# A change to a kernel

A Trainium2 kernel in Tile. Each change is traced through the code before it is run; then its result is given, and at the end why.

## The inputs

From the reference program:

~~~python
kernel_name = 'mk_gps_d1_gnn_r16_367c94'
~~~

The reference program's inputs, by name, type and shape:

~~~text
x: float32 [6250, 256]
src: int32 [100000]
dst: int32 [100000]
edge_weight: float32 [100000]
L0_gnn_W: float32 [256, 256]
L0_gnn_b: float32 [256]
L0_gnn_gamma: float32 [256]
L0_gnn_beta: float32 [256]
L0_mix_Wq: float32 [256, 256]
L0_mix_Wkv: float32 [512, 256]
L0_mix_Wproj: float32 [256, 256]
L0_mix_bproj: float32 [256]
L0_ffn_gate_w: float32 [256, 16]
L0_ffn_gate_b: float32 [16]
L0_ffn_w1: float32 [16, 256, 512]
L0_ffn_b1: float32 [16, 512]
L0_ffn_w2: float32 [16, 512, 256]
L0_ffn_b2: float32 [16, 256]
L0_ffn_gamma: float32 [256]
L0_ffn_beta: float32 [256]
~~~

## The kernel

This version passes the check below. Parts that the changes do not touch are left out, as marked.

~~~python
from contextlib import ExitStack
import concourse.bass as bass
import concourse.tile as tile
from concourse import mybir
from concourse._compat import with_exitstack
from concourse.bass import IndirectOffsetOnAxis
from concourse.masks import make_identity
F32 = mybir.dt.float32
BF = mybir.dt.bfloat16
I32 = mybir.dt.int32
I16 = mybir.dt.int16
AF = mybir.ActivationFunctionType
OP = mybir.AluOpType
AX = mybir.AxisListType
P = 128
N = 6250
D = 256
NT = (N + P - 1) // P
NFULL = N // P
GRP = 4
NG = (NT + GRP - 1) // GRP
HEAD = 32
EPS = 1e-5
E_ALL = 100000
EP = 125
EC = E_ALL // EP
BLK = 256
NB = (E_ALL + NT * (BLK - 1)) // BLK
NCOL = NB * BLK // P
DEGC = 8
NE = 16
F = 512
FJ = F // P
KB = (2 * N + NE * (BLK - 1)) // BLK
# ... lines 35 to 42 stand in the diff
    def bcast(ap, n):
        return bass.AP(tensor=ap.tensor, offset=ap.offset, ap=[[0, P], [1, n]])
    keep = ctx.enter_context(tc.tile_pool(name="keep", bufs=1))
    dram = ctx.enter_context(tc.tile_pool(name="dram", bufs=1, space=bass.MemoryType.DRAM))
    hs = dram.tile([N, D], F32, name="hs")
    slots = dram.tile([P * NCOL, 3], I32, name="slots")
    xslots = dram.tile([KB * BLK, D], F32, name="xslots")
    yslots = dram.tile([KB * BLK, D], F32, name="yslots")
    ident = keep.tile([P, P], F32, name="ident")
    make_identity(nc, ident)
    iota_row = keep.tile([P, P], F32, name="iota_row")
    nc.gpsimd.iota(iota_row, pattern=[[1, P]], base=0, channel_multiplier=0,
                   allow_small_or_imprecise_dtypes=True)
    iota_p = keep.tile([P, 1], F32, name="iota_p")
    nc.gpsimd.iota(iota_p, pattern=[[0, 1]], base=0, channel_multiplier=1,
                   allow_small_or_imprecise_dtypes=True)
    ones = keep.tile([P, P], F32, name="ones")
    v.memset(ones, 1.0)
    before = keep.tile([P, P], F32, name="before")
    v.tensor_scalar(before, iota_row, iota_p, None, op0=OP.is_gt)
    eps_t = keep.tile([P, 1], F32, name="eps_t")
    v.memset(eps_t, EPS)
    heads = keep.tile([P, P], F32, name="heads")
# ... lines 66 to 68 left out
    dinv = keep.tile([P, NT], F32, name="dinv")
    tile_off = keep.tile([P, NB], I32, name="tile_off")
    mv1 = keep.tile([P, NT, 2], F32, name="mv1")
    v.memset(mv1, 1.0)
    rs1 = keep.tile([P, NT], F32, name="rs1")
    logits = keep.tile([P, NT, NE], F32, name="logits")
    v.memset(logits, 0.0)
    w12 = keep.tile([P, NT, 2], F32, name="w12")
    slot_i = keep.tile([P, NT, 2], I32, name="slot_i")
    wrow_i = keep.tile([P, KB], I32, name="wrow_i")
    last = keep.tile([P, 2, D], F32, name="last")
    X = keep.tile([P, NT, D], F32, name="X")
    AGG = keep.tile([P, NT, D], F32, name="AGG")
    v.memset(AGG[:, NFULL, :], 0.0)
    def stats(pool, mv, src_tile):
        r = src_tile.shape[0]
        st = pool.tile([P, 6], F32, name="bnst", bufs=4)
        v.bn_stats(st[:r], src_tile)
        v.bn_aggr(mv, st[:r])
    def inv_std(pool, rs, var):
        sd = pool.tile([P, rs.shape[1]], F32, name="sd", bufs=2)
        p = rs.shape[0]
        nc.scalar.activation(sd[:p], var, AF.Sqrt, bias=eps_t[:p], scale=1.0)
# ... lines 92 to 133 stand in the diff
    packf = pack.bitcast(F32)
    addr = epool.tile([EP, EC], I32, name="addr")
    with tc.tile_pool(name="sort", bufs=1) as sp, \
            tc.tile_pool(name="sort_ps", bufs=1, space=bass.MemoryType.PSUM) as sps:
        dst_i = sp.tile([EP, EC], I32, name="dst_i")
        src_i = sp.tile([EP, EC], I32, name="src_i")
        ew_t = sp.tile([EP, EC], F32, name="ew_t")
        nc.sync.dma_start(dst_i, dst.rearrange("(p c) -> p c", p=EP))
        nc.scalar.dma_start(src_i, src.rearrange("(p c) -> p c", p=EP))
        nc.scalar.dma_start(ew_t, ew.rearrange("(p c) -> p c", p=EP))
        empty = sp.tile([P, NCOL * 3], I32, name="empty")
        v.memset(empty, 0)
        nc.sync.dma_start(slots.rearrange("(p c) w -> p (c w)", p=P), empty)
        zero = empty.bitcast(F32)[:, :8 * D].rearrange("p (q c) -> p q c", q=8)
        for s in range(0, KB * BLK, 8 * P):
            nc.scalar.dma_start(xslots[s:s + 8 * P, :].rearrange("(p q) c -> p q c", q=8), zero)
        nc.scalar.dma_start(last[:, 0, :], bcast(f_gamma, D))
        nc.scalar.dma_start(last[:, 1, :], bcast(f_beta, D))
        for t0 in range(0, NFULL, 8):
            nc.sync.dma_start(X[:, t0:t0 + 8, :],
                              x[t0 * P:(t0 + 8) * P, :].rearrange("(t p) c -> p t c", p=P))
        nc.sync.dma_start(X[:rows(NFULL), NFULL, :], x[NFULL * P:, :])
        tid_i = sp.tile([EP, EC], I32, name="tid_i")
        v.tensor_scalar(tid_i, dst_i, 7, None, op0=OP.logical_shift_right)
        tid = sp.tile([EP, EC], BF, name="tid")
        v.tensor_copy(tid, tid_i)
        loc_i = sp.tile([EP, EC], I32, name="loc_i")
        v.tensor_scalar(loc_i, dst_i, P - 1, None, op0=OP.bitwise_and)
        v.tensor_copy(pack[:, :, 0], src_i)
        v.tensor_copy(packf[:, :, 1], loc_i)
# ... lines 164 to 170 stand in the diff
        v.tensor_scalar(loc_i, pos_i, P - 1, None, op0=OP.bitwise_and)
        v.tensor_scalar(tid_i, pos_i, 7, None, op0=OP.logical_shift_right)
        v.scalar_tensor_tensor(addr, loc_i, float(NCOL), tid_i, op0=OP.mult, op1=OP.add)
        for c in range(EC):
            s = nc.gpsimd.indirect_dma_start(
                out=slots, out_offset=IndirectOffsetOnAxis(ap=addr[:, c:c + 1], axis=0),
                in_=pack[:, c, :], in_offset=None)
            tc.declare_no_dep(s.ins, group="edges",
                              reason="every edge has a slot of its own")
            tc.add_to_no_dep_group("edges", s.ins)
        deg = sps.tile([P, 64], F32, name="deg")
        for c0 in range(0, EC, DEGC):
            loc = sp.tile([EP, DEGC, P], F32, name="loc", bufs=2)
            v.tensor_tensor(loc, packf[:, c0:c0 + DEGC, 1:2].to_broadcast([EP, DEGC, P]),
                            iota_row[:EP, None, :].to_broadcast([EP, DEGC, P]), op=OP.is_equal)
            wt = sp.tile([EP, DEGC, NT], F32, name="wt", bufs=2)
# ... lines 187 to 202 left out
    with tc.tile_pool(name="proj", bufs=2) as wp, \
            tc.tile_pool(name="proj_ps", bufs=2, space=bass.MemoryType.PSUM) as ps, \
            tc.tile_pool(name="ctx_ps", bufs=1, space=bass.MemoryType.PSUM) as cps:
        def weight(ap, n, name):
            w = wp.tile([P, 2, n], F32, name=name, bufs=1)
            nc.scalar.dma_start(w, ap.rearrange("(k p) n -> p k n", p=P))
            return w
        w_sb = weight(W, D, "w_sb")
        wq_sb = weight(wqT, D, "wq_sb")
        wkv_sb = weight(wkvT, 2 * D, "wkv_sb")
        vaug = []
        for i in range(2):
            va = wp.tile([P, 2, P + 1], F32, name=f"vaug{i}", bufs=1)
            v.memset(va[:, :, P:], 1.0)
            vaug.append(va)
# ... lines 218 to 231 stand in the diff
                normalise(xn[:r], X[:r, t, :], mv1[:r, t, :], rs1[:r, t:t + 1])
                tp = ps.tile([P, 2, P], F32, name="tp")
                for k in range(2):
                    nc.tensor.transpose(tp[:, k, :r], xn[:r, k * P:(k + 1) * P], ident[:r, :r])
                nc.scalar.copy(xnT[:, :, o:o + r], tp[:, :, :r])
                kv = ps.tile([P, 2 * D], F32, name="kv")
                for k in range(2):
                    nc.tensor.matmul(kv[:r], xnT[:, k, o:o + r], wkv_sb[:, k, :],
                                     start=(k == 0), stop=(k == 1))
                va = vaug[t % 2]
                nc.scalar.copy(va[:r, :, :P], kv[:r, D:].rearrange("p (j e) -> p j e", j=2))
                kf = wp.tile([P, D], F32, name="kf")
                elu1(kf[:r], kv[:r, :D], [P, D], "ke")
                hp = ps.tile([P, 512], F32, name="qh")
# ... lines 246 to 259 left out
                nc.sync.dma_start(hs[t0 * P:t0 * P + n, :].rearrange("(t p) c -> p t c", p=P),
                                  AGG[:, t0:t1, :])
            else:
                for t in range(t0, t1):
                    nc.sync.dma_start(hs[t * P:t * P + rows(t), :], AGG[:rows(t), t, :])
        ctx_bd = wp.tile([P, 2, P], F32, name="ctx_bd", bufs=1)
        sum_bd = wp.tile([P, 2, P], F32, name="sum_bd", bufs=1)
        for j in range(2):
            v.tensor_mul(ctx_bd[:, j, :], ctx_ps[j][:, :P], heads)
            v.tensor_scalar(sum_bd[:, j, :], heads, ctx_ps[j][:, P:P + 1], None, op0=OP.mult)
        for g in range(NG):
            n0, n1 = g * 512, min(N, (g + 1) * 512)
            n = n1 - n0
            for j in range(2):
                num = ps.tile([P, 512], F32, name="kv")
# ... lines 275 to 281 stand in the diff
    edge.close()
    with tc.tile_pool(name="msg", bufs=4) as mp, \
            tc.tile_pool(name="msg_ps", bufs=4, space=bass.MemoryType.PSUM) as ps:
        es = mp.tile([P, NCOL, 3], I32, name="es", bufs=1)
        nc.sync.dma_start(es.rearrange("p c w -> p (c w)"),
                          slots.rearrange("(p c) w -> p (c w)", p=P))
        esf = es.bitcast(F32)
        offs = []
        for k in range(NB):
            if k % 8 == 0:
                n = min(8, NB - k)
                _, offs = nc.values_load_multi_w_load_instructions(
                    tile_off[0:1, k:k + n], engines=[mybir.EngineType.DVE], min_val=0,
                    max_val=(NT - 1) * D,
                    skip_runtime_bounds_check_because="a block's bucket is 0 to NT - 1 by its count")
            part = ps.tile([P, D], F32, name="part")
            for u in range(2):
                c = 2 * k + u
                hrow = mp.tile([P, D], F32, name="hrow", bufs=8)
# ... lines 301 to 303 left out
                hot = mp.tile([P, P], F32, name="hot")
# ... lines 305 to 309 left out
    with tc.tile_pool(name="res", bufs=3) as ep, \
            tc.tile_pool(name="res_ps", bufs=2, space=bass.MemoryType.PSUM) as ps:
        par = ep.tile([P, 4, D], F32, name="par", bufs=1)
        for i, a in enumerate((b, gamma, beta, bproj)):
            nc.scalar.dma_start(par[:, i, :], bcast(a, D))
        gb = ep.tile([P, NE], F32, name="gb", bufs=1)
        nc.scalar.dma_start(gb, bcast(gate_b, NE))
        wproj_sb = ep.tile([P, 2, D], F32, name="wproj_sb", bufs=1)
        nc.scalar.dma_start(wproj_sb, wprojT.rearrange("(k p) n -> p k n", p=P))
        gw = ep.tile([P, 2, NE], F32, name="gw", bufs=1)
        nc.scalar.dma_start(gw, gate_w.rearrange("(k p) n -> p k n", p=P))
        RG = 7
        for t0 in range(0, NT, RG):
            ts_ = range(t0, t0 + RG)
            mv = ep.tile([P, RG, 2], F32, name="mv", bufs=2)
            rs = ep.tile([P, RG], F32, name="rs", bufs=2)
# ... lines 326 to 333 left out
            mv2 = ep.tile([P, RG, 2], F32, name="mv2", bufs=2)
            rs2 = ep.tile([P, RG], F32, name="rs2", bufs=2)
# ... lines 336 to 342 left out
                xn = ep.tile([P, D], F32, name="xn")
# ... lines 344 to 346 left out
                mix = ps.tile([P, D], F32, name="mix")
# ... lines 348 to 360 left out
                tp = ps.tile([P, 2, P], F32, name="tp")
                for k in range(2):
                    nc.tensor.transpose(tp[:, k, :r], AGG[:r, t, k * P:(k + 1) * P], ident[:r, :r])
                yT = ep.tile([P, 2, P], F32, name="yT")
                nc.scalar.copy(yT[:, :, :r], tp[:, :, :r])
                gl = ps.tile([P, NE], F32, name="gl")
# ... lines 367 to 370 left out
    with tc.tile_pool(name="gate", bufs=1) as gp, \
            tc.tile_pool(name="gate_ps", bufs=1, space=bass.MemoryType.PSUM) as gps:
        full = [P, NT, NE]
        ie = iota_row[:, None, :NE].to_broadcast(full)
        key = gp.tile([P, NT, 2], F32, name="key")
        top = gp.tile([P, NT, 2], F32, name="top")
        hit = gp.tile(full, F32, name="top_hit")
# ... lines 378 to 384 left out
                v.scalar_tensor_tensor(logits, hit, -3.0e38, logits, op0=OP.mult, op1=OP.add)
        v.tensor_sub(w12[:, :, 1], top[:, :, 1], top[:, :, 0])
        ex = gp.tile([P, NT], F32, name="ex")
        nc.scalar.activation(ex, w12[:, :, 1], AF.Exp)
        den = gp.tile([P, NT], F32, name="den")
        v.tensor_scalar(den, ex, 1.0, None, op0=OP.add)
        v.reciprocal(w12[:, :, 0], den)
        v.tensor_mul(w12[:, :, 1], ex, w12[:, :, 0])
        tok = gp.tile([P, NT], F32, name="tok")
        nc.gpsimd.iota(tok, pattern=[[P, NT]], base=0, channel_multiplier=1,
                       allow_small_or_imprecise_dtypes=True)
        v.tensor_scalar(tok, tok, float(N), 64.0, op0=OP.is_ge, op1=OP.mult)
        keyb = gp.tile([P, 2 * NT], BF, name="keyb")
        v.tensor_tensor(keyb.rearrange("p (t k) -> p t k", k=2), key,
# ... lines 399 to 405 stand in the diff
            for k in range(2):
                s = nc.gpsimd.indirect_dma_start(
                    out=xslots, out_offset=IndirectOffsetOnAxis(ap=slot_i[:rows(t), t, k:k + 1], axis=0),
                    in_=AGG[:rows(t), t, :], in_offset=None)
                tc.declare_no_dep(s.ins, group="tokens",
                                  reason="every token has slots of its own")
                tc.add_to_no_dep_group("tokens", s.ins)
    with tc.tile_pool(name="ffn", bufs=2) as fp, \
            tc.tile_pool(name="ffn_ps", bufs=2, space=bass.MemoryType.PSUM) as ps:
        for k in range(KB):
            wt = fp.tile([P, WROW], F32, name="wt", bufs=3)
            nc.gpsimd.indirect_dma_start(
                out=wt, out_offset=None, in_=experts,
                in_offset=IndirectOffsetOnAxis(ap=wrow_i[:, k:k + 1], axis=0))
# ... lines 420 to 423 left out
            xs = fp.tile([P, 2, D], F32, name="xs", bufs=3)
            nc.sync.dma_start(xs, xslots[k * BLK:(k + 1) * BLK, :].rearrange("(u p) c -> p u c", p=P))
            tp = ps.tile([P, 2, BLK], F32, name="tp")
# ... lines 427 to 429 left out
            xT = fp.tile([P, 2, BLK], F32, name="xT")
            v.tensor_copy(xT, tp)
            hT = fp.tile([P, FJ, BLK], F32, name="hT")
            for j in range(FJ):
                hp = ps.tile([P, BLK], F32, name="hp")
# ... lines 435 to 440 left out
                yp = ps.tile([P, D], F32, name="yp")
# ... lines 442 to 446 left out
    with tc.tile_pool(name="fin", bufs=3) as fp:
        RG = 7
        for t0 in range(0, NT, RG):
            mv = fp.tile([P, RG, 2], F32, name="mv", bufs=2)
            rs = fp.tile([P, RG], F32, name="rs", bufs=2)
# ... lines 452 to 456 left out
                    part = fp.tile([P, D], F32, name="part", bufs=6)
# ... lines 458 to 477 left out
    w1, b1 = a["L0_ffn_w1"], a["L0_ffn_b1"]
    w2, b2 = a["L0_ffn_w2"], a["L0_ffn_b2"]
    experts = np.concatenate([
        w1.reshape(NE, 2, P, F).transpose(0, 2, 1, 3).reshape(NE, P, 2 * F),
        w2.reshape(NE, FJ, P, D).transpose(0, 2, 1, 3).reshape(NE, P, FJ * D),
        b1.reshape(NE, FJ, P).transpose(0, 2, 1),
        np.broadcast_to(b2[:, None, :], (NE, P, D)),
    ], axis=2).reshape(NE * P, WROW)
# ... lines 486 to 504 left out
~~~

## The check

Each version is built for the chip and then run in the instruction-level simulator with its race detector on. The run must end, and the outputs must be finite and agree with the reference within bounds. A version can fail by a data race, a semaphore race, a deadlock, NaN or inf, wrong values, a read of memory that it has not written, or a refusal by the build. The simulator fills memory that was never written with NaN and refuses most reads of bytes that still belong to an earlier tile. Tile gives a tile its slot at its first write; tiles of one tag take their slots in the order in which the code first writes them, while other ready work may be reordered; a deadlock over slots is found when the kernel is built.

## Change 1, to the kernel above

~~~diff
--- before.py
+++ after.py
@@ -35,8 +35,563 @@
 WROW = 2 * F + FJ * D + FJ + D
 def rows(t):
     return min(P, N - t * P)
+def bucket(nc, pool, psum, key, n_buckets, n_blocks, pos, blk_of, ones, before):
+    v = nc.vector
+    p, n = key.shape
+    cnt = pool.tile([p, n_buckets], F32, name="cnt")
+    one_b = pool.tile([p, n], BF, name="one_b")
+    v.memset(one_b, 1.0)
+    v.memset(pos, 1.0)
+    for t in range(n_buckets):
+        hit = pool.tile([p, n], BF, name="hit", bufs=3)
+        v.tensor_scalar(hit, key, float(t), None, op0=OP.is_equal, op1=OP.add,
+                        accum_out=cnt[:, t:t + 1])
+    tot = psum.tile([p, 64], F32, name="tot")
+    nc.tensor.matmul(tot[:, :n_buckets], ones[:p, :p], cnt, start=True, stop=True)
+    pre = psum.tile([p, 64], F32, name="pre")
+    nc.tensor.matmul(pre[:, :n_buckets], before[:p, :p], cnt, start=True, stop=True)
+    nblk_i = pool.tile([p, n_buckets], I32, name="nblk_i")
+    v.tensor_scalar(nblk_i, tot[:, :n_buckets], float(BLK - 1), None, op0=OP.add)
+    v.tensor_scalar(nblk_i, nblk_i, 8, None, op0=OP.logical_shift_right)
+    nblk = pool.tile([p, n_buckets], F32, name="nblk")
+    v.tensor_copy(nblk, nblk_i)
+    first = pool.tile([p, n_buckets], F32, name="first")
+    v.tensor_tensor_scan(first, ones[:p, :n_buckets], nblk, 0.0, op0=OP.mult, op1=OP.add)
+    v.tensor_sub(first, first, nblk)
+    base = pool.tile([p, n_buckets], F32, name="base")
+    v.scalar_tensor_tensor(base, first, float(BLK), pre[:, :n_buckets], op0=OP.mult, op1=OP.add)
+    for t in range(n_buckets):
+        hit = pool.tile([p, n], BF, name="hit", bufs=3)
+        v.tensor_scalar(hit, key, float(t), None, op0=OP.is_equal)
+        run = pool.tile([p, n], F32, name="run", bufs=2)
+        v.tensor_tensor_scan(run, one_b, hit, base[:, t:t + 1], op0=OP.mult, op1=OP.add)
+        v.copy_predicated(pos, hit.bitcast(I16), run)
+    iota_b = pool.tile([p, n_blocks], F32, name="iota_b")
+    nc.gpsimd.iota(iota_b, pattern=[[1, n_blocks]], base=0, channel_multiplier=0,
+                   allow_small_or_imprecise_dtypes=True)
+    v.memset(blk_of, 0.0)
+    for t in range(1, n_buckets):
+        v.scalar_tensor_tensor(blk_of, iota_b, first[:, t:t + 1], blk_of, op0=OP.is_ge, op1=OP.add)
+CPR = 8
+ER = (E_ALL + CPR * P - 1) // (CPR * P)
+EW = CPR * P
+NCH = (E_ALL + P - 1) // P
+NCA = ER * CPR
+WIN = 128
+HI = WIN // 16
+HB = 168
+PADC = E_ALL - (ER - 1) * EW
+def win_of(c):
+    return max(0, min(NT * P - WIN, (8 * c - 56) // 16 * 16))
+def node_blocks():
+    out, c = [], 0
+    while c < NCH:
+        base, cs = win_of(c), []
+        while c < NCH and win_of(c) + WIN <= base + 2 * P:
+            cs.append(c)
+            c += 1
+        out.append((base, win_of(cs[-1]) + WIN - base, cs))
+    return out
+def load_rows(eng, t, a):
+    n = (ER - 2) * EW
+    eng.dma_start(t[:ER - 2, :], a[:n].rearrange("(p c) -> p c", p=ER - 2))
+    eng.dma_start(t[ER - 2:ER - 1, :], a[n:n + EW].rearrange("(p c) -> p c", p=1))
+    eng.dma_start(t[ER - 1:ER, :PADC], a[n + EW:].rearrange("(p c) -> p c", p=1))
 @with_exitstack
-def gps_layer(ctx: ExitStack, tc: tile.TileContext, x, src, dst, ew, W, b, gamma, beta, wqT, wkvT,
+def gps_layer(ctx: ExitStack, tc: tile.TileContext, x, src, dst, ew, **rest):
+    nc = tc.nc
+    v = nc.vector
+    top = ctx.enter_context(tc.tile_pool(name="top", bufs=1))
+    loc_e = top.tile([ER, EW], F32, name="loc_e")
+    src_e = top.tile([ER, EW], I32, name="src_e")
+    ew_e = top.tile([ER, EW], F32, name="ew_e")
+    flag = top.tile([1, 1], I32, name="flag")
+    with tc.tile_pool(name="chk", bufs=1) as cp, \
+            tc.tile_pool(name="chk_ps", bufs=1, space=bass.MemoryType.PSUM) as cps:
+        dst_e = cp.tile([ER, EW], I32, name="dst_e")
+        v.memset(dst_e[:, PADC:], N - 50)
+        v.memset(ew_e[:, PADC:], 0.0)
+        v.memset(src_e[:, PADC:], 0)
+        load_rows(nc.sync, dst_e, dst)
+        load_rows(nc.scalar, ew_e, ew)
+        load_rows(nc.scalar, src_e, src)
+        lo = cp.tile([ER, CPR + 2], F32, name="lo")
+        nc.gpsimd.iota(lo, pattern=[[16, CPR // 2 + 1], [0, 2]], base=-64, channel_multiplier=8 * CPR,
+                       allow_small_or_imprecise_dtypes=True)
+        v.tensor_scalar(lo, lo, 0.0, float(NT * P - WIN), op0=OP.max, op1=OP.min)
+        v.tensor_tensor(loc_e.rearrange("p (j e) -> p j e", j=CPR),
+                        dst_e.rearrange("p (j e) -> p j e", j=CPR),
+                        lo[:, 1:CPR + 1, None].to_broadcast([ER, CPR, P]), op=OP.subtract)
+        ends = cp.tile([ER, 2], F32, name="ends")
+        v.tensor_reduce(ends[:, 0:1], loc_e, axis=AX.X, op=OP.max)
+        v.tensor_reduce(ends[:, 1:2], loc_e, axis=AX.X, op=OP.min)
+        outside = cp.tile([ER, 2], F32, name="outside")
+        v.tensor_scalar(outside[:, 0:1], ends[:, 0:1], float(WIN), None, op0=OP.is_ge)
+        v.tensor_scalar(outside[:, 1:2], ends[:, 1:2], 0.0, None, op0=OP.is_lt)
+        one = cp.tile([ER, 1], F32, name="one")
+        v.memset(one, 1.0)
+        n_out = cps.tile([1, 2], F32, name="n_out")
+        nc.tensor.matmul(n_out, one, outside, start=True, stop=True)
+        tot = cp.tile([1, 1], F32, name="tot")
+        v.tensor_reduce(tot, n_out, axis=AX.X, op=OP.add)
+        v.tensor_scalar(flag, tot, 0.0, None, op0=OP.is_equal)
+    ok = nc.values_load(flag[0:1, 0:1], min_val=0, max_val=1,
+                        skip_runtime_bounds_check_because="a comparison's result")
+    with tc.If(ok) as cmp:
+        windowed_layer(tc, x, loc_e, src_e, ew_e, **rest)
+    with cmp.Else():
+        general_layer(tc, x, src, dst, ew, **rest)
+@with_exitstack
+def windowed_layer(ctx: ExitStack, tc: tile.TileContext, x, loc_e, src_e, ew_e, W, b, gamma, beta,
+                   wqT, wkvT, wprojT, bproj, gate_w, gate_b, experts, f_gamma, f_beta, out):
+    nc = tc.nc
+    v = nc.vector
+    def bcast(ap, n):
+        return bass.AP(tensor=ap.tensor, offset=ap.offset, ap=[[0, P], [1, n]])
+    keep = ctx.enter_context(tc.tile_pool(name="w_keep", bufs=1))
+    dram = ctx.enter_context(tc.tile_pool(name="w_dram", bufs=1, space=bass.MemoryType.DRAM))
+    hs = dram.tile([N, D], F32, name="w_hs")
+    xslots = dram.tile([KB * BLK, D], F32, name="w_xslots")
+    yslots = dram.tile([KB * BLK, D], F32, name="w_yslots")
+    X = keep.tile([P, NT, D], F32, name="X")
+    for t0 in range(0, NFULL, 8):
+        nc.sync.dma_start(X[:, t0:t0 + 8, :],
+                          x[t0 * P:(t0 + 8) * P, :].rearrange("(t p) c -> p t c", p=P))
+    nc.sync.dma_start(X[:rows(NFULL), NFULL, :], x[NFULL * P:, :])
+    ident = keep.tile([P, P], F32, name="ident")
+    make_identity(nc, ident)
+    iota_row = keep.tile([P, P], F32, name="iota_row")
+    nc.gpsimd.iota(iota_row, pattern=[[1, P]], base=0, channel_multiplier=0,
+                   allow_small_or_imprecise_dtypes=True)
+    iota_p = keep.tile([P, 1], F32, name="iota_p")
+    nc.gpsimd.iota(iota_p, pattern=[[0, 1]], base=0, channel_multiplier=1,
+                   allow_small_or_imprecise_dtypes=True)
+    ones = keep.tile([P, P], F32, name="ones")
+    v.memset(ones, 1.0)
+    before = keep.tile([P, P], F32, name="before")
+    v.tensor_scalar(before, iota_row, iota_p, None, op0=OP.is_gt)
+    zero_b = keep.tile([P, 512], BF, name="zero_b")
+    v.memset(zero_b, 0.0)
+    eps_t = keep.tile([P, 1], F32, name="eps_t")
+    v.memset(eps_t, EPS)
+    heads = keep.tile([P, P], F32, name="heads")
+    v.memset(heads, 0.0)
+    for h in range(P // HEAD):
+        v.memset(heads[h * HEAD:(h + 1) * HEAD, h * HEAD:(h + 1) * HEAD], 1.0)
+    dinv = keep.tile([P, NT], F32, name="dinv")
+    rsd = keep.tile([P, NT], F32, name="rsd")
+    nmr = keep.tile([P, NT], F32, name="nmr")
+    mv1 = keep.tile([P, NT, 2], F32, name="mv1")
+    v.memset(mv1, 1.0)
+    rs1 = keep.tile([P, NT], F32, name="rs1")
+    nm1 = keep.tile([P, NT], F32, name="nm1")
+    mv2 = keep.tile([P, NT, 2], F32, name="mv2")
+    v.memset(mv2, 1.0)
+    rs2 = keep.tile([P, NT], F32, name="rs2")
+    logits = keep.tile([P, NT, NE], F32, name="logits")
+    v.memset(logits, 0.0)
+    w12 = keep.tile([P, NT, 2], F32, name="w12")
+    slot_i = keep.tile([P, NT, 2], I32, name="slot_i")
+    wrow_i = keep.tile([P, KB], I32, name="wrow_i")
+    last = keep.tile([P, 2, D], F32, name="last")
+    nc.scalar.dma_start(last[:, 0, :], bcast(f_gamma, D))
+    nc.scalar.dma_start(last[:, 1, :], bcast(f_beta, D))
+    loc_t = keep.tile([P, NCA], F32, name="loc_t")
+    w_t = keep.tile([P, NCA], F32, name="w_t")
+    src_t = keep.tile([P, NCA], I32, name="src_t")
+    GT = keep.tile([P, 2, NT * P], F32, name="GT")
+    v.memset(GT[:, :, N:], 0.0)
+    def stats(pool, mv, src_tile):
+        r = src_tile.shape[0]
+        st = pool.tile([P, 6], F32, name="bnst", bufs=4)
+        v.bn_stats(st[:r], src_tile)
+        v.bn_aggr(mv, st[:r])
+    def inv_std(pool, rs, var):
+        sd = pool.tile([P, rs.shape[1]], F32, name="sd", bufs=2)
+        p = rs.shape[0]
+        nc.scalar.activation(sd[:p], var, AF.Sqrt, bias=eps_t[:p], scale=1.0)
+        v.reciprocal(rs, sd[:p])
+    def normalise(dst_tile, src_tile, mv, rs):
+        v.tensor_scalar(dst_tile, src_tile, mv[:, 0:1], rs, op0=OP.subtract, op1=OP.mult)
+    with tc.tile_pool(name="deg", bufs=1) as sp, \
+            tc.tile_pool(name="deg_ps", bufs=1, space=bass.MemoryType.PSUM) as sps:
+        sf = sp.tile([ER, EW], F32, name="sf")
+        v.tensor_copy(sf, src_e)
+        loc_i = sp.tile([P, NCA], I32, name="loc_i")
+        def columns(rows_e, outs):
+            for h in range(2):
+                tp = sps.tile([P, CPR // 2, ER], F32, name="tpe", bufs=2)
+                for j in range(CPR // 2):
+                    c0 = (h * CPR // 2 + j) * P
+                    nc.tensor.transpose(tp[:, j, :], rows_e[:, c0:c0 + P], ident[:ER, :ER])
+                for o, copy in outs:
+                    copy(o.rearrange("e (p j) -> e j p", j=CPR)[:, h * CPR // 2:(h + 1) * CPR // 2, :], tp)
+        columns(loc_e, [(loc_i, v.tensor_copy), (loc_t, nc.scalar.copy)])
+        columns(ew_e, [(w_t, nc.scalar.copy)])
+        columns(sf, [(src_t, v.tensor_copy)])
+        lo_i = sp.tile([P, NCA], I32, name="lo_i")
+        hi_i = sp.tile([P, NCA], I32, name="hi_i")
+        v.tensor_scalar(lo_i, loc_i, 15, None, op0=OP.bitwise_and)
+        v.tensor_scalar(hi_i, loc_i, 4, None, op0=OP.logical_shift_right)
+        w3 = sp.tile([P, NCA, 3], BF, name="w3")
+        left = sp.tile([P, NCA], F32, name="left")
+        nc.gpsimd.tensor_copy(w3[:, :, 0], w_t)
+        nc.gpsimd.tensor_sub(left, w_t, w3[:, :, 0])
+        nc.gpsimd.tensor_copy(w3[:, :, 1], left)
+        nc.gpsimd.tensor_sub(left, left, w3[:, :, 1])
+        nc.gpsimd.tensor_copy(w3[:, :, 2], left)
+        deg = sps.tile([16, 3, 512], F32, name="deg")
+        for i in range(3):
+            nc.tensor.matmul(deg[:, i, :3 * HB], zero_b[:, :16], zero_b[:, :3 * HB], start=True, stop=False)
+        C = NCA // 16
+        for c0 in range(0, NCA, C):
+            lo1 = sp.tile([P, C, 16], BF, name="lo1", bufs=3)
+            v.tensor_tensor(lo1, lo_i[:, c0:c0 + C, None].to_broadcast([P, C, 16]),
+                            iota_row[:, None, :16].to_broadcast([P, C, 16]), op=OP.is_equal)
+            hi1 = sp.tile([P, C, HI], BF, name="hi1", bufs=3)
+            v.tensor_tensor(hi1, hi_i[:, c0:c0 + C, None].to_broadcast([P, C, HI]),
+                            iota_row[:, None, :HI].to_broadcast([P, C, HI]), op=OP.is_equal)
+            hw = sp.tile([P, C, HI, 3], BF, name="hw", bufs=3)
+            nc.gpsimd.tensor_tensor(hw, hi1[:, :, :, None].to_broadcast([P, C, HI, 3]),
+                                    w3[:, c0:c0 + C, None, :].to_broadcast([P, C, HI, 3]), op=OP.mult)
+            for c in range(c0, min(c0 + C, NCH)):
+                h0 = win_of(c) // 16
+                while h0 < win_of(c) // 16 + HI:
+                    i = h0 // HB
+                    h1 = min(win_of(c) // 16 + HI, (i + 1) * HB)
+                    o = h0 - win_of(c) // 16
+                    nc.tensor.matmul(deg[:, i, (h0 - i * HB) * 3:(h1 - i * HB) * 3], lo1[:, c - c0, :],
+                                     hw[:, c - c0, o:o + h1 - h0, :].rearrange("p h s -> p (h s)"),
+                                     start=False, stop=False)
+                    h0 = h1
+        for i in range(3):
+            nc.tensor.matmul(deg[:, i, :3 * HB], zero_b[:, :16], zero_b[:, :3 * HB], start=False, stop=True)
+        for t in range(NT):
+            stats(sp, mv1[:rows(t), t, :], X[:rows(t), t, :])
+        inv_std(sp, rs1, mv1[:, :, 1])
+        v.scalar_tensor_tensor(nm1, mv1[:, :, 0], -1.0, rs1, op0=OP.mult, op1=OP.mult)
+        deg16 = sp.tile([16, 3, HB], F32, name="deg16")
+        for i in range(3):
+            v.tensor_reduce(deg16[:, i, :], deg[:, i, :3 * HB].rearrange("p (h s) -> p h s", s=3),
+                            axis=AX.X, op=OP.add)
+        dinv16 = sp.tile([16, 3 * HB], F32, name="dinv16")
+        nc.scalar.activation(dinv16, deg16.rearrange("p i h -> p (i h)"), AF.Sqrt, bias=ones[:16, 0:1], scale=1.0)
+        v.reciprocal(dinv16, dinv16)
+        spread = sp.tile([16, 8, P], F32, name="spread")
+        v.memset(spread, 0.0)
+        for a in range(8):
+            v.tensor_copy(spread[:, a, a * 16:(a + 1) * 16], ident[:16, :16])
+        dps = sps.tile([P, NT], F32, name="dps")
+        d8 = dinv16[:, :8 * NT].rearrange("p (t a) -> p t a", a=8)
+        for a in range(8):
+            nc.tensor.matmul(dps, spread[:, a, :], d8[:, :, a], start=(a == 0), stop=(a == 7))
+        v.tensor_copy(dinv, dps)
+        v.tensor_mul(rsd, rs1, dinv)
+        v.scalar_tensor_tensor(nmr, mv1[:, :, 0], -1.0, rsd, op0=OP.mult, op1=OP.mult)
+        TG = 7
+        for t0 in range(0, NT, TG):
+            xs = sp.tile([P, TG, D], F32, name="xs_t", bufs=3)
+            for t in range(t0, t0 + TG):
+                r = rows(t)
+                o = xs[:r, t - t0, :]
+                if t % 3 == 2:
+                    nc.scalar.activation(o, X[:r, t, :], AF.Identity, bias=nmr[:r, t:t + 1], scale=rsd[:r, t:t + 1])
+                else:
+                    normalise(o, X[:r, t, :], mv1[:r, t, :], rsd[:r, t:t + 1])
+            n = min(NFULL, t0 + TG) - t0
+            nc.sync.dma_start(hs[t0 * P:(t0 + n) * P, :].rearrange("(t p) c -> p t c", p=P), xs[:, :n, :])
+            if n < TG:
+                nc.sync.dma_start(hs[NFULL * P:, :], xs[:rows(NFULL), n, :])
+            for t in range(t0, t0 + TG):
+                r = rows(t)
+                tp = sps.tile([P, 2, P], F32, name="tps", bufs=2)
+                for k in range(2):
+                    nc.tensor.transpose(tp[:, k, :r], xs[:r, t - t0, k * P:(k + 1) * P], ident[:r, :r])
+                nc.scalar.copy(GT[:, :, t * P:t * P + r], tp[:, :, :r])
+    msg = ctx.enter_context(ExitStack())
+    mp = msg.enter_context(tc.tile_pool(name="w_msg", bufs=4))
+    aps = msg.enter_context(tc.tile_pool(name="acc_ps", bufs=2, space=bass.MemoryType.PSUM))
+    ps = msg.enter_context(tc.tile_pool(name="mix_ps", bufs=5, space=bass.MemoryType.PSUM))
+    cps = msg.enter_context(tc.tile_pool(name="ctx_ps", bufs=1, space=bass.MemoryType.PSUM))
+    wp = msg.enter_context(tc.tile_pool(name="w_wts", bufs=1))
+    def bank(name):
+        return ps.tile([P, 512], F32, name=name, tag="bank")
+    def weight(ap, n, name):
+        w = wp.tile([P, 2, n], F32, name=name)
+        nc.scalar.dma_start(w, ap.rearrange("(k p) n -> p k n", p=P))
+        return w
+    wq_sb = weight(wqT, D, "wq_sb")
+    wkv_sb = weight(wkvT, 2 * D, "wkv_sb")
+    w_sb = weight(W, D, "w_sb")
+    wproj_sb = weight(wprojT, D, "wproj_sb")
+    gw = weight(gate_w, NE, "gw")
+    par = wp.tile([P, 4, D], F32, name="par")
+    for i, a in enumerate((b, gamma, beta, bproj)):
+        nc.scalar.dma_start(par[:, i, :], bcast(a, D))
+    gb = wp.tile([P, NE], F32, name="gb")
+    nc.scalar.dma_start(gb, bcast(gate_b, NE))
+    v.tensor_scalar(par[:, 1:3, :], par[:, 1:3, :], 0.5, None, op0=OP.mult)
+    vaug = []
+    for i in range(2):
+        va = wp.tile([P, 2, P + 1], F32, name=f"vaug{i}")
+        v.memset(va[:, :, P:], 1.0)
+        vaug.append(va)
+    ctx_ps = cps.tile([P, 2, 256], F32, name="ctx")
+    def elu1(dst_tile, src_ps, shape, name):
+        e = mp.tile(shape, F32, name=name, bufs=2)
+        e = e[tuple(slice(0, n) for n in src_ps.shape)]
+        v.tensor_scalar(e, src_ps, 0.0, None, op0=OP.min)
+        nc.scalar.activation(e, e, AF.Exp)
+        v.scalar_tensor_tensor(dst_tile, src_ps, 0.0, e, op0=OP.max, op1=OP.add)
+    def transposed(xn):
+        r = xn.shape[0]
+        tp = bank("tp").rearrange("p (k c) -> p k c", k=4)
+        for k in range(2):
+            nc.tensor.transpose(tp[:, k, :r], xn[:, k * P:(k + 1) * P], ident[:r, :r])
+        return tp[:, :2, :r]
+    def attend(t):
+        r = rows(t)
+        xn = mp.tile([P, D], F32, name="xn", bufs=3)
+        nc.scalar.activation(xn[:r], X[:r, t, :], AF.Identity, bias=nm1[:r, t:t + 1], scale=rs1[:r, t:t + 1])
+        xnT = mp.tile([P, 2, P], F32, name="xnT", bufs=2)
+        nc.scalar.copy(xnT[:, :, :r], transposed(xn[:r]))
+        kv = bank("kv")
+        for k in range(2):
+            nc.tensor.matmul(kv[:r], xnT[:, k, :r], wkv_sb[:, k, :], start=(k == 0), stop=(k == 1))
+        va = vaug[t % 2]
+        nc.scalar.copy(va[:r, :, :P], kv[:r, D:].rearrange("p (j e) -> p j e", j=2))
+        kf = mp.tile([P, D], F32, name="kf", bufs=2)
+        elu1(kf[:r], kv[:r, :D], [P, D], "ke")
+        for j in range(2):
+            nc.tensor.matmul(ctx_ps[:, j, :P + 1], kf[:r, j * P:(j + 1) * P], va[:r, j, :],
+                             start=(t == 0 and j == 0), stop=(t == NT - 1 and j == 1))
+    ctx_bd = wp.tile([P, 2, P], F32, name="ctx_bd")
+    sum_bd = wp.tile([P, 2, P], F32, name="sum_bd")
+    def context():
+        for j in range(2):
+            v.tensor_mul(ctx_bd[:, j, :], ctx_ps[:, j, :P], heads)
+            v.tensor_scalar(sum_bd[:, j, :], heads, ctx_ps[:, j, P:P + 1], None, op0=OP.mult)
+    def query(xns):
+        n = sum(xn.shape[0] for xn in xns)
+        xnT = mp.tile([P, 2, 2 * P], F32, name="xqT", bufs=2)
+        o = 0
+        for xn in xns:
+            r = xn.shape[0]
+            nc.scalar.copy(xnT[:, :, o:o + r], transposed(xn))
+            o += r
+        qp = bank("qp").rearrange("p (j c) -> p j c", j=2)
+        for j in range(2):
+            for k in range(2):
+                nc.tensor.matmul(qp[:, j, :n], wq_sb[:, k, j * P:(j + 1) * P], xnT[:, k, :n],
+                                 start=(k == 0), stop=(k == 1))
+        q = mp.tile([P, 2, 2 * P], F32, name="q", bufs=2)
+        elu1(q[:, :, :n], qp[:, :, :n], [P, 2, 2 * P], "qe")
+        num = bank("num").rearrange("p (j c) -> p j c", j=2)
+        den = bank("den").rearrange("p (j c) -> p j c", j=2)
+        for j in range(2):
+            nc.tensor.matmul(num[:, j, :n], ctx_bd[:, j, :], q[:, j, :n], start=True, stop=True)
+            nc.tensor.matmul(den[:, j, :n], sum_bd[:, j, :], q[:, j, :n], start=True, stop=True)
+        inv = mp.tile([P, 2, 2 * P], F32, name="qe", bufs=2)
+        v.tensor_scalar(inv[:, :, :n], den[:, :, :n], 1e-6, None, op0=OP.max)
+        v.reciprocal(inv[:, :, :n], inv[:, :, :n])
+        v.tensor_mul(q[:, :, :n], num[:, :, :n], inv[:, :, :n])
+        return q
+    def residual(ts_):
+        n = len(ts_)
+        mv = mp.tile([P, n, 2], F32, name="mv", bufs=2)
+        rs = mp.tile([P, n], F32, name="rs", bufs=2)
+        v.memset(mv, 1.0)
+        hh = []
+        for i, t in enumerate(ts_):
+            r = rows(t)
+            hp = bank("hp")
+            for k in range(2):
+                nc.tensor.matmul(hp[:r, :D], GT[:, k, t * P:t * P + r], w_sb[:, k, :], start=(k == 0), stop=(k == 1))
+            h = mp.tile([P, D], F32, name="h", bufs=4)
+            v.scalar_tensor_tensor(h[:r], hp[:r, :D], dinv[:r, t:t + 1], par[:r, 0, :], op0=OP.mult, op1=OP.add)
+            stats(mp, mv[:r, i, :], h[:r])
+            hh.append(h)
+        inv_std(mp, rs, mv[:, :, 1])
+        xns = []
+        for t in ts_:
+            r = rows(t)
+            xn = mp.tile([P, D], F32, name="xn2", bufs=4)
+            nc.scalar.activation(xn[:r], X[:r, t, :], AF.Identity, bias=nm1[:r, t:t + 1], scale=rs1[:r, t:t + 1])
+            xns.append(xn[:r])
+        q = query(xns)
+        for i, t in enumerate(ts_):
+            r, h, xn = rows(t), hh[i], xns[i]
+            v.scalar_tensor_tensor(xn, xn, 0.5, par[:r, 2, :], op0=OP.mult, op1=OP.add)
+            v.scalar_tensor_tensor(h[:r], h[:r], mv[:r, i, 0:1], par[:r, 1, :], op0=OP.subtract, op1=OP.mult)
+            v.scalar_tensor_tensor(h[:r], h[:r], rs[:r, i:i + 1], xn, op0=OP.mult, op1=OP.add)
+            x1 = X[:r, t, :]
+            v.scalar_tensor_tensor(x1, h[:r], 0.0, x1, op0=OP.max, op1=OP.add)
+            mix = bank("mix")
+            for k in range(2):
+                nc.tensor.matmul(mix[:r, :D], q[:, k, i * P:i * P + r], wproj_sb[:, k, :], start=(k == 0), stop=(k == 1))
+            m = mp.tile([P, D], F32, name="m", bufs=2)
+            v.tensor_add(m[:r], mix[:r, :D], par[:r, 3, :])
+            v.tensor_add(x1, x1, m[:r])
+            stats(mp, mv2[:r, t, :], x1)
+        inv_std(mp, rs2[:, ts_[0]:ts_[0] + n], mv2[:, ts_[0]:ts_[0] + n, 1])
+        for i, t in enumerate(ts_):
+            r = rows(t)
+            y = mp.tile([P, D], F32, name="y2", bufs=3)
+            normalise(y[:r], X[:r, t, :], mv2[:r, t, :], rs2[:r, t:t + 1])
+            yT = mp.tile([P, 2, P], F32, name="yT", bufs=2)
+            nc.scalar.copy(yT[:, :, :r], transposed(y[:r]))
+            gl = bank("gl")
+            for k in range(2):
+                nc.tensor.matmul(gl[:r, :NE], yT[:, k, :r], gw[:, k, :], start=(k == 0), stop=(k == 1))
+            v.tensor_add(logits[:r, t, :], gl[:r, :NE], gb[:r])
+    pieces = [lambda t=t: attend(t) for t in range(NT)] + [context]
+    blocks = node_blocks()
+    zero = wp.tile([P, 2 * D], F32, name="zero")
+    v.memset(zero, 0.0)
+    zero = zero[:, None, :].to_broadcast([P, 4, 2 * D])
+    per = 4
+    done = 0
+    for i, (base, width, cs) in enumerate(blocks):
+        acc = aps.tile([P, 2, 2 * P], F32, name="acc")
+        nc.tensor.matmul(acc.rearrange("p k n -> p (k n)"), zero_b[:, :P], zero_b, start=True, stop=False)
+        for c in cs:
+            hrow = mp.tile([P, D], F32, name="hrow", bufs=16)
+            nc.gpsimd.indirect_dma_start(
+                out=hrow, out_offset=None, in_=hs,
+                in_offset=IndirectOffsetOnAxis(ap=src_t[:, c:c + 1], axis=0))
+            hot = mp.tile([P, WIN], F32, name="hot", bufs=6)
+            v.tensor_scalar(hot, iota_row, loc_t[:, c:c + 1], w_t[:, c:c + 1], op0=OP.is_equal, op1=OP.mult)
+            o = win_of(c) - base
+            for k in range(2):
+                nc.tensor.matmul(acc[:, k, o:o + WIN], hrow[:, k * P:(k + 1) * P], hot,
+                                 start=False, stop=False)
+        nc.tensor.matmul(acc.rearrange("p k n -> p (k n)"), zero_b[:, :P], zero_b, start=False, stop=True)
+        g = GT[:, :, base:base + width]
+        v.tensor_add(g, g, acc[:, :, :width])
+        if i * 8 * P < KB * BLK:
+            nc.sync.dma_start(xslots[i * 8 * P:(i + 1) * 8 * P, :].rearrange("(p q u) c -> p q (u c)", q=4, u=2), zero)
+        for p in pieces[i * per:(i + 1) * per]:
+            p()
+        if (i + 1) * per >= len(pieces):
+            limit = blocks[i + 1][0] // P if i + 1 < len(blocks) else NT
+            while done < limit:
+                n = min(2, limit - done)
+                residual(range(done, done + n))
+                done += n
+    msg.close()
+    with tc.tile_pool(name="w_gate", bufs=1) as gp, \
+            tc.tile_pool(name="w_gate_ps", bufs=1, space=bass.MemoryType.PSUM) as gps:
+        full = [P, NT, NE]
+        ie = iota_row[:, None, :NE].to_broadcast(full)
+        key = gp.tile([P, NT, 2], F32, name="key")
+        top = gp.tile([P, NT, 2], F32, name="top")
+        hit = gp.tile(full, F32, name="top_hit")
+        for k in range(2):
+            v.tensor_reduce(top[:, :, k], logits, axis=AX.X, op=OP.max)
+            v.tensor_tensor(hit, logits, top[:, :, k:k + 1].to_broadcast(full), op=OP.is_lt)
+            v.scalar_tensor_tensor(hit, hit, float(NE), ie, op0=OP.mult, op1=OP.add)
+            v.tensor_reduce(key[:, :, k], hit, axis=AX.X, op=OP.min)
+            if k == 0:
+                v.tensor_tensor(hit, ie, key[:, :, 0:1].to_broadcast(full), op=OP.is_equal)
+                v.scalar_tensor_tensor(logits, hit, -3.0e38, logits, op0=OP.mult, op1=OP.add)
+        v.tensor_sub(w12[:, :, 1], top[:, :, 1], top[:, :, 0])
+        ex = gp.tile([P, NT], F32, name="ex")
+        nc.scalar.activation(ex, w12[:, :, 1], AF.Exp)
+        den = gp.tile([P, NT], F32, name="den")
+        v.tensor_scalar(den, ex, 1.0, None, op0=OP.add)
+        v.reciprocal(w12[:, :, 0], den)
+        v.tensor_mul(w12[:, :, 1], ex, w12[:, :, 0])
+        tok = gp.tile([P, NT], F32, name="tok")
+        nc.gpsimd.iota(tok, pattern=[[P, NT]], base=0, channel_multiplier=1,
+                       allow_small_or_imprecise_dtypes=True)
+        v.tensor_scalar(tok, tok, float(N), 64.0, op0=OP.is_ge, op1=OP.mult)
+        keyb = gp.tile([P, 2 * NT], BF, name="keyb")
+        v.tensor_tensor(keyb.rearrange("p (t k) -> p t k", k=2), key,
+                        tok[:, :, None].to_broadcast([P, NT, 2]), op=OP.add)
+        pos = gp.tile([P, 2 * NT], F32, name="kpos")
+        blk_of = gp.tile([P, KB], F32, name="kblk")
+        bucket(nc, gp, gps, keyb, NE, KB, pos, blk_of, ones, before)
+        v.tensor_scalar(slot_i.rearrange("p t k -> p (t k)"), pos, -1.0, None, op0=OP.add)
+        v.tensor_scalar(wrow_i, blk_of, float(P), None, op0=OP.mult)
+        for t in range(NT):
+            r = rows(t)
+            y = gp.tile([P, D], F32, name="y3", bufs=8)
+            normalise(y[:r], X[:r, t, :], mv2[:r, t, :], rs2[:r, t:t + 1])
+            for k in range(2):
+                s = nc.gpsimd.indirect_dma_start(
+                    out=xslots, out_offset=IndirectOffsetOnAxis(ap=slot_i[:r, t, k:k + 1], axis=0),
+                    in_=y[:r], in_offset=None)
+                tc.declare_no_dep(s.ins, group="w_tokens",
+                                  reason="every token has slots of its own")
+                tc.add_to_no_dep_group("w_tokens", s.ins)
+    with tc.tile_pool(name="w_ffn", bufs=2) as fp, \
+            tc.tile_pool(name="w_ffn_ps", bufs=2, space=bass.MemoryType.PSUM) as ps:
+        offs = []
+        for k in range(KB):
+            if k % 8 == 0:
+                _, offs = nc.values_load_multi_w_load_instructions(
+                    wrow_i[0:1, k:k + 8], engines=[mybir.EngineType.SP], min_val=0,
+                    max_val=(NE - 1) * P,
+                    skip_runtime_bounds_check_because="a block's expert is 0 to NE - 1 by its count")
+            wt = fp.tile([P, WROW], F32, name="wt", bufs=4)
+            nc.sync.dma_start(wt, experts[bass.ds(offs[k % 8], P), :])
+            w1 = wt[:, :2 * F].rearrange("p (c f) -> p c f", c=2)
+            w2 = wt[:, 2 * F:2 * F + FJ * D].rearrange("p (j d) -> p j d", j=FJ)
+            b1 = wt[:, 2 * F + FJ * D:2 * F + FJ * D + FJ]
+            b2 = wt[:, WROW - D:]
+            xs = fp.tile([P, 2, D], F32, name="xs", bufs=3)
+            nc.sync.dma_start(xs, xslots[k * BLK:(k + 1) * BLK, :].rearrange("(u p) c -> p u c", p=P))
+            tp = ps.tile([P, 2, BLK], F32, name="tp")
+            for u in range(2):
+                for c in range(2):
+                    nc.tensor.transpose(tp[:, c, u * P:(u + 1) * P], xs[:, u, c * P:(c + 1) * P], ident)
+            xT = fp.tile([P, 2, BLK], F32, name="xT")
+            v.tensor_copy(xT, tp)
+            hT = fp.tile([P, FJ, BLK], F32, name="hT")
+            for j in range(FJ):
+                hp = ps.tile([P, BLK], F32, name="hp", bufs=3)
+                for c in range(2):
+                    nc.tensor.matmul(hp, w1[:, c, j * P:(j + 1) * P], xT[:, c, :],
+                                     start=(c == 0), stop=(c == 1))
+                nc.scalar.activation(hT[:, j, :], hp, AF.Relu, bias=b1[:, j:j + 1], scale=1.0)
+            y = fp.tile([P, 2, D], F32, name="y")
+            for u in range(2):
+                yp = ps.tile([P, D], F32, name="yp")
+                for j in range(FJ):
+                    nc.tensor.matmul(yp, hT[:, j, u * P:(u + 1) * P], w2[:, j, :],
+                                     start=(j == 0), stop=(j == FJ - 1))
+                v.tensor_add(y[:, u, :], yp, b2)
+            nc.scalar.dma_start(yslots[k * BLK:(k + 1) * BLK, :].rearrange("(u p) c -> p u c", p=P), y)
+    with tc.tile_pool(name="w_fin", bufs=3) as fp:
+        RG = 7
+        for t0 in range(0, NT, RG):
+            mv = fp.tile([P, RG, 2], F32, name="mv", bufs=2)
+            rs = fp.tile([P, RG], F32, name="rs", bufs=2)
+            v.memset(mv, 1.0)
+            ys = []
+            for t in range(t0, t0 + RG):
+                r = rows(t)
+                y = fp.tile([P, D], F32, name="y4", bufs=2 * RG)
+                normalise(y[:r], X[:r, t, :], mv2[:r, t, :], rs2[:r, t:t + 1])
+                for k in range(2):
+                    part = fp.tile([P, D], F32, name="part", bufs=12)
+                    nc.gpsimd.indirect_dma_start(
+                        out=part[:r], out_offset=None, in_=yslots,
+                        in_offset=IndirectOffsetOnAxis(ap=slot_i[:r, t, k:k + 1], axis=0))
+                    v.scalar_tensor_tensor(y[:r], part[:r], w12[:r, t, k:k + 1], y[:r], op0=OP.mult, op1=OP.add)
+                stats(fp, mv[:r, t - t0, :], y[:r])
+                ys.append(y)
+            inv_std(fp, rs, mv[:, :, 1])
+            for t in range(t0, t0 + RG):
+                r, i = rows(t), t - t0
+                y = ys[i]
+                v.scalar_tensor_tensor(y[:r], y[:r], mv[:r, i, 0:1], last[:r, 0, :], op0=OP.subtract, op1=OP.mult)
+                v.scalar_tensor_tensor(y[:r], y[:r], rs[:r, i:i + 1], last[:r, 1, :], op0=OP.mult, op1=OP.add)
+                o = fp.tile([P, D], F32, name="o")
+                nc.gpsimd.tensor_add(o[:r], y[:r], X[:r, t, :])
+                nc.sync.dma_start(out[t * P:t * P + r, :], o[:r])
+@with_exitstack
+def general_layer(ctx: ExitStack, tc: tile.TileContext, x, src, dst, ew, W, b, gamma, beta, wqT, wkvT,
               wprojT, bproj, gate_w, gate_b, experts, f_gamma, f_beta, out):
     nc = tc.nc
     v = nc.vector
@@ -92,42 +647,6 @@
         v.reciprocal(rs, sd[:p])
     def normalise(dst_tile, src_tile, mv, rs):
         v.tensor_scalar(dst_tile, src_tile, mv[:, 0:1], rs, op0=OP.subtract, op1=OP.mult)
-    def bucket(pool, psum, key, n_buckets, n_blocks, pos, blk_of):
-        p, n = key.shape
-        cnt = pool.tile([p, n_buckets], F32, name="cnt")
-        one_b = pool.tile([p, n], BF, name="one_b")
-        v.memset(one_b, 1.0)
-        v.memset(pos, 1.0)
-        for t in range(n_buckets):
-            hit = pool.tile([p, n], BF, name="hit", bufs=3)
-            v.tensor_scalar(hit, key, float(t), None, op0=OP.is_equal, op1=OP.add,
-                            accum_out=cnt[:, t:t + 1])
-        tot = psum.tile([p, 64], F32, name="tot")
-        nc.tensor.matmul(tot[:, :n_buckets], ones[:p, :p], cnt, start=True, stop=True)
-        pre = psum.tile([p, 64], F32, name="pre")
-        nc.tensor.matmul(pre[:, :n_buckets], before[:p, :p], cnt, start=True, stop=True)
-        nblk_i = pool.tile([p, n_buckets], I32, name="nblk_i")
-        v.tensor_scalar(nblk_i, tot[:, :n_buckets], float(BLK - 1), None, op0=OP.add)
-        v.tensor_scalar(nblk_i, nblk_i, 8, None, op0=OP.logical_shift_right)
-        nblk = pool.tile([p, n_buckets], F32, name="nblk")
-        v.tensor_copy(nblk, nblk_i)
-        first = pool.tile([p, n_buckets], F32, name="first")
-        v.tensor_tensor_scan(first, ones[:p, :n_buckets], nblk, 0.0, op0=OP.mult, op1=OP.add)
-        v.tensor_sub(first, first, nblk)
-        base = pool.tile([p, n_buckets], F32, name="base")
-        v.scalar_tensor_tensor(base, first, float(BLK), pre[:, :n_buckets], op0=OP.mult, op1=OP.add)
-        for t in range(n_buckets):
-            hit = pool.tile([p, n], BF, name="hit", bufs=3)
-            v.tensor_scalar(hit, key, float(t), None, op0=OP.is_equal)
-            run = pool.tile([p, n], F32, name="run", bufs=2)
-            v.tensor_tensor_scan(run, one_b, hit, base[:, t:t + 1], op0=OP.mult, op1=OP.add)
-            v.copy_predicated(pos, hit.bitcast(I16), run)
-        iota_b = pool.tile([p, n_blocks], F32, name="iota_b")
-        nc.gpsimd.iota(iota_b, pattern=[[1, n_blocks]], base=0, channel_multiplier=0,
-                       allow_small_or_imprecise_dtypes=True)
-        v.memset(blk_of, 0.0)
-        for t in range(1, n_buckets):
-            v.scalar_tensor_tensor(blk_of, iota_b, first[:, t:t + 1], blk_of, op0=OP.is_ge, op1=OP.add)
     edge = ctx.enter_context(ExitStack())
     epool = edge.enter_context(tc.tile_pool(name="edge", bufs=1, side="right"))
     pack = epool.tile([EP, EC, 3], I32, name="pack")
@@ -164,7 +683,7 @@
         v.tensor_copy(packf[:, :, 2], ew_t)
         pos = sp.tile([EP, EC], F32, name="pos")
         blk_of = sp.tile([EP, NB], F32, name="blk_of")
-        bucket(sp, sps, tid, NT, NB, pos, blk_of)
+        bucket(nc, sp, sps, tid, NT, NB, pos, blk_of, ones, before)
         v.tensor_scalar(tile_off[:EP], blk_of, float(D), None, op0=OP.mult)
         pos_i = sp.tile([EP, EC], I32, name="pos_i")
         v.tensor_scalar(pos_i, pos, -1.0, None, op0=OP.add)
@@ -218,14 +737,14 @@
         ctx_ps = [cps.tile([P, 512], F32, name=f"ctx{j}") for j in range(2)]
         def elu1(dst_tile, src_ps, shape, name):
             r, n = src_ps.shape
-            e = wp.tile(shape, F32, name=name)
+            e = wp.tile(shape, F32, name=name, bufs=1)
             v.tensor_scalar(e[:r, :n], src_ps, 0.0, None, op0=OP.min)
             nc.scalar.activation(e[:r, :n], e[:r, :n], AF.Exp)
             v.scalar_tensor_tensor(dst_tile, src_ps, 0.0, e[:r, :n], op0=OP.max, op1=OP.add)
         for g in range(NG):
             t0, t1 = g * GRP, min(NT, (g + 1) * GRP)
             n = min(N, t1 * P) - t0 * P
-            xnT = wp.tile([P, 2, GRP * P], F32, name="xnT")
+            xnT = wp.tile([P, 2, GRP * P], F32, name="xnT", bufs=1)
             for t in range(t0, t1):
                 r, o = rows(t), (t - t0) * P
                 xn = wp.tile([P, D], F32, name="xn", bufs=3)
@@ -275,7 +794,7 @@
                 nc.tensor.matmul(num[:, :n], ctx_bd[:, j, :], qT[:, j, n0:n1], start=True, stop=True)
                 den = ps.tile([P, 512], F32, name="qh")
                 nc.tensor.matmul(den[:, :n], sum_bd[:, j, :], qT[:, j, n0:n1], start=True, stop=True)
-                inv = wp.tile([P, 512], F32, name="qe")
+                inv = wp.tile([P, 512], F32, name="qe", bufs=1)
                 v.tensor_scalar(inv[:, :n], den[:, :n], 1e-6, None, op0=OP.max)
                 v.reciprocal(inv[:, :n], inv[:, :n])
                 v.tensor_mul(qT[:, j, n0:n1], num[:, :n], inv[:, :n])
@@ -399,7 +918,7 @@
                         tok[:, :, None].to_broadcast([P, NT, 2]), op=OP.add)
         pos = gp.tile([P, 2 * NT], F32, name="kpos")
         blk_of = gp.tile([P, KB], F32, name="kblk")
-        bucket(gp, gps, keyb, NE, KB, pos, blk_of)
+        bucket(nc, gp, gps, keyb, NE, KB, pos, blk_of, ones, before)
         v.tensor_scalar(slot_i.rearrange("p t k -> p (t k)"), pos, -1.0, None, op0=OP.add)
         v.tensor_scalar(wrow_i, blk_of, float(P), iota_p, op0=OP.mult, op1=OP.add)
         for t in range(NT):
~~~

### Trace

1. Hunks in order.
- Hunk 1 lifts `bucket` to module level. It adds `gps_layer` (pools `top`, `chk`, `chk_ps`, `tc.If(ok)`) and `windowed_layer` (new SBUF, PSUM and DRAM pools), and renames the old layer `general_layer`.
- Hunk 2 removes the nested `bucket`.
- Hunk 3 passes `nc, ones, before` to the edge `bucket`.
- Hunk 4 sets `bufs=1` on tags `ke`, `qe`, `xnT`.
- Hunk 5 sets `bufs=1` on `inv` (tag `qe`).
- Hunk 6 passes the new arguments to the gate `bucket`.

2. Constants: ER=98, EW=1024, PADC=672, NCH=782, NCA=784, NT=49, rows(48)=106, KB=64, WROW=2308.

3. Edge tiles. Is every byte written? `load_rows` fills rows 0–95, row 96, and row 97 up to column 672. `memset(...[:, PADC:])` fills the remainder. Padding has dst 6200, weight 0 and src 0.

4. Does `lo` equal `win_of`? `lo[p,j+1]` = 64p−64+16·((j+1)//2). For c=8p+j, (8c−56)//16·16 is the same expression, and both clamp to 0..6144. At c=0 both give 0, and at c=400 both give 3136. At c=781 both give 6144, so padding has loc 56, inside the window. The contents of `dst` are not printed, so the branch taken is unknown. Both branches are built.

5. `columns`. `tp` is 4·98·4=1568 B, one bank. The view `"e (p j) -> e j p"` puts chunk 8p+j in column c, and h=0,1 cover j=0..7. VectorE and ScalarE both read `tp` for `loc_e`. The Trainium skill ("PSUM — Partial Sum Buffer") counts two readers on one bank as a collision, but Tile serialises two engines on one bank of a tile. The GpSimd operands `w3`, `left`, `hi1` and `hw` are all in SBUF.

6. `deg`. Three zero matmuls with `start=True` write 504 columns in each bank and set the written-bits. The later `start=False` matmuls add. The largest h1 is 384+8=392, below 504, and the `while` loop splits at 168 and 336. C=49 divides 784. `d8[:, t, a]` is h=8t+a, which `spread` places on partition 16a+lo, node 128t+16a+lo. The pool's banks are tpe 2, deg 3, dps 1, tps 2, exactly 8.

7. `hs` and `GT`. At t0=0, n=7. At t0=42, n=6, and the tail DMA sends `xs[:106, 6, :]`, so all 6250 rows of `hs` are written before the gathers. `GT[:, :, :N]` comes from the ScalarE copies and `GT[:, :, N:]` from the memset. Reads of `X` on tile 48 all carry `[:r]`. `mv1` and `mv2` are memset before `inv_std` reads 128 partitions.

8. Block loop. Away from the ends, a block holds 9 windows and the base advances by 144, about 43 blocks in all. The offset satisfies o+128 ≤ 256, and the zero matmul opens all 512 columns of `acc`. Zeroing of `xslots` runs for i=0..15, 1024 rows each, 16384 in total. The 50 `pieces` finish at i=12 with `attend(48)` and `context`, and the first `residual` follows in that trip. So `ctx_bd` exists before `query` reads it, and `X` is overwritten only after every `attend`. Does `residual` read an unfinished `GT`? `limit = blocks[i + 1][0] // P` admits only tiles wholly below the next base, and later blocks write from that base upward.

9. `ctx_ps` holds two groups in one bank. `start=(t == 0 and j == 0)` clears the bits once. The first j=1 matmul finds columns 256..384 clear and overwrites them, then accumulates. The same PSUM page names this as a working idiom for disjoint columns. In `qp`, the j=0 group ends before the j=1 `start`, which clears bits and leaves data intact.

10. Slots. PSUM is acc 2, bank 5, ctx 1, which makes 8. Each `hp` is freed once `h` is formed, each `tp` after its copy, and `qp` after `elu1`. Only `num` and `den` must be live together. `h` and `xn2` need 2 of 4 slots. `qe` holds `e` and then `inv`. The last stage keeps 7 `y4` tiles of 14. No write waits on a reader traced after it.

11. Windowed SBUF in bytes, each tile padded to 32, against about 212,800.
- `top`: 12320.
- `w_keep`: 100352+2560+64+1024+1344+1664+3136+256+2048+9408 = 121856.
- `w_msg`: 55·1024+320 = 56640.
- `w_wts`: 10240+128+4096+64+2112+2048+2048 = 20736.

The total is 211552, which leaves about 1,200 B. The `deg` pool is about 65.5 KB on top of 134176, and `w_ffn` is 36992+22528. Both fit. `w_ffn_ps` takes 2+3+2=7 banks.

12. Expert stage. `wrow_i` = 128·expert, at most 1920, so `bass.ds(offs[k % 8], P)` ends within the 2048 rows of `experts`. The 64 blocks make 8 full loads of 8 values. Scatters and gathers index `slot_i[:r]`, so padded tokens are never used. `yslots` is written for all 64 blocks before the gathers.

13. General layer. The lifted `bucket` matches the removed one line for line, and no explicit wait goes with it. With `bufs=1`, each `e`, `inv` and `xnT` is read within its own trip before the next is written, as far as the printed lines go. Lines 246–259 are left out.

In the `proj` stage, `top` 12320, `keep` 111872, `edge` 12800 and the printed `proj` tags 24640 sum to 161632. The allocation of `qT` is left out. Two rows of 6250 fp32 would add about 50016, for 211648, which is under the limit. Whether `qT` is still live in the `ffn` stage is not printed, so that total cannot be formed.

14. Values. The degree uses a three-term bf16 split of the weights with fp32 sums. Aggregation happens before `W`, which is linear. The reference formulas and lines 326–360 are left out, so the residual mix cannot be compared.

15. Weighing. The printed lines show no certain fault. The open risks, in the order met, are a build refusal for space (margins near 1.2 KB in both branches, one resting on unprinted tiles), then a mismatch with the unprinted reference. The riskiest new access is the `start=False` first write to `ctx_ps[:, 1, :P + 1]`, which `start=(t == 0 and j == 0)` closes. The forecast is a pass.

Verdict before the run: it passes the check (chance of passing: 60 in 100).

### Result

The version passed the check. It also gave the right result on a Trainium2 chip.

## Why change 1 passed

A near version read memory that it had not written, or went out of bounds:

~~~text
RuntimeError: Attempt to read data for sbuf tensor GT_168 (id: 41) accessed memory that's partially uninitialized
~~~

From that version to this one:

~~~diff
--- before.py
+++ after.py
@@ -201,4 +201,5 @@
     src_t = keep.tile([P, NCA], I32, name="src_t")
     GT = keep.tile([P, 2, NT * P], F32, name="GT")
+    v.memset(GT[:, :, N:], 0.0)
     def stats(pool, mv, src_tile):
         r = src_tile.shape[0]
@@ -353,5 +354,5 @@
         xn = mp.tile([P, D], F32, name="xn", bufs=3)
         nc.scalar.activation(xn[:r], X[:r, t, :], AF.Identity, bias=nm1[:r, t:t + 1], scale=rs1[:r, t:t + 1])
-        xnT = mp.tile([P, 2, P], F32, name="xnT", bufs=3)
+        xnT = mp.tile([P, 2, P], F32, name="xnT", bufs=2)
         nc.scalar.copy(xnT[:, :, :r], transposed(xn[:r]))
         kv = bank("kv")
@@ -429,5 +430,5 @@
             for k in range(2):
                 nc.tensor.matmul(mix[:r, :D], q[:, k, i * P:i * P + r], wproj_sb[:, k, :], start=(k == 0), stop=(k == 1))
-            m = mp.tile([P, D], F32, name="m", bufs=3)
+            m = mp.tile([P, D], F32, name="m", bufs=2)
             v.tensor_add(m[:r], mix[:r, :D], par[:r, 3, :])
             v.tensor_add(x1, x1, m[:r])
@@ -446,4 +447,7 @@
     pieces = [lambda t=t: attend(t) for t in range(NT)] + [context]
     blocks = node_blocks()
+    zero = wp.tile([P, 2 * D], F32, name="zero")
+    v.memset(zero, 0.0)
+    zero = zero[:, None, :].to_broadcast([P, 4, 2 * D])
     per = 4
     done = 0
@@ -465,4 +469,6 @@
         g = GT[:, :, base:base + width]
         v.tensor_add(g, g, acc[:, :, :width])
+        if i * 8 * P < KB * BLK:
+            nc.sync.dma_start(xslots[i * 8 * P:(i + 1) * 8 * P, :].rearrange("(p q u) c -> p q (u c)", q=4, u=2), zero)
         for p in pieces[i * per:(i + 1) * per]:
             p()
~~~

The narrowest point is the tail of `GT`, which is `NT * P` = 6272 columns wide. The copies into `GT[:, :, t * P:t * P + r]` stop at 6144+106 = 6250, so nothing else writes the last 22 columns before the block loop's add.

`win_of` clamps at 6144. The last of the 43 blocks therefore has base 6048 and width 224, and `v.tensor_add(g, g, acc[:, :, :width])` reads `GT` up to column 6272. The block before it ends at 6160. `v.memset(GT[:, :, N:], 0.0)` writes exactly columns 6250 to 6271 before that read.

The near version lacked this line and stopped with "sbuf tensor GT_168 ... partially uninitialized". The message names the tensor only, so the add is the likely instruction. The matmuls in `residual` read no further than `t * P + r`.

The deciding rule comes from the message: in the simulator a VectorE read must cover only written bytes, even where the sum is never used. No later line consumes those columns, so harm on a chip is unlikely (not run). The old layer has no `GT`, and its counterpart is `v.memset(AGG[:, NFULL, :], 0.0)`.

The trace in hindsight. The forecast was right. Step 7 decided it by pairing the copies with the memset of `GT[:, :, N:]`, though it never named the last block's add as the reader of that tail, and step 15 ranked `ctx_ps` as riskier. 

Steps 13 and 14 rested on left-out lines: `qT`, the residual mix and the reference. The build settles the space doubt for both branches. `GT` exists only in `windowed_layer`, so the near version's message shows that branch running, which likely answers step 4 and settles step 14 for that branch. The `Else` branch was then likely built but not run.

To carry over. Where a tile is padded to a multiple of 128 and updated in place by sliding windows, compute where the last window ends and find the line that writes the padding before that read.
